# First full version of a typed GNN layer on raw engine queues: layer norm, per-type message table, indirect gather, one-hot segment sum, typed node update

A Trainium2 kernel in raw Bass, reviewed for correctness before it was run.

## The reference

~~~python
import numpy as np
import jax
import jax.numpy as jnp
def _softmax(x, axis=-1):
    return jax.nn.softmax(x, axis=axis)
def _gelu(x):
    return jax.nn.gelu(x, approximate=True)
def _silu(x):
    return jax.nn.silu(x)
def _sigmoid(x):
    return jax.nn.sigmoid(x)
def _layernorm(x, axis=-1, eps=1e-05):
    m = jnp.mean(x, axis=axis, keepdims=True)
    v = jnp.var(x, axis=axis, keepdims=True)
    return (x - m) / jnp.sqrt(v + eps)
def _scatter_add(tgt, idx, src, axis=0):
    return tgt.at[idx].add(src)
def _segment_sum(src, seg, n):
    return jax.ops.segment_sum(src, seg, n)
kernel_name = 'mk_gnn_preln_d1_gnn_r8_93fdd7'
def setup_inputs(seed: int=0):
    np.random.seed(seed)
    _w = jnp.asarray
    def _rec_inputs():
        import jax
        import jax.numpy as jnp
        _gk = jax.random.key(seed)
        x = -0.000202 + 1 * jax.random.normal(jax.random.fold_in(_gk, 1), (6250, 128), jnp.float32)
        _s = jax.random.randint(jax.random.fold_in(_gk, 2), (100000,), 0, 6250, jnp.int32)
        _d = jax.random.randint(jax.random.fold_in(_gk, 3), (100000,), 0, 6250, jnp.int32)
        _loop = jnp.arange(6250, dtype=jnp.int32)
        src = jnp.concatenate([_s, _d, _loop])
        dst = jnp.concatenate([_d, _s, _loop])
        _o = jnp.argsort(dst, stable=True)
        src = src[_o]
        dst = dst[_o]
        edge_type_3 = jax.random.randint(jax.random.fold_in(_gk, 12), (206250,), 0, 3, jnp.int32)
        node_type_3 = jax.random.randint(jax.random.fold_in(_gk, 13), (6250,), 0, 3, jnp.int32)
        return (x, src, dst, edge_type_3, node_type_3)
    x, src, dst, edge_type_3, node_type_3 = _rec_inputs()
    def _L0_gnn_setup():
        import jax, jax.numpy as jnp
        import numpy as np
        N_NODES = 6250
        N_EDGES = 100000
        D = 128
        T = 3
        NODE_IN = D + T * D
        key = jax.random.key(seed)
        ks = jax.random.split(key, 8)
        scale = 0.05
        return {'node_feature': jax.random.normal(ks[0], (N_NODES, D), jnp.float32), 'W_e': jax.random.normal(ks[1], (T, D, D), jnp.float32) * scale, 'b_e': jnp.zeros((T, D), jnp.float32), 'W_n': jax.random.normal(ks[2], (T, D, NODE_IN), jnp.float32) * scale, 'b_n': jnp.zeros((T, D), jnp.float32), 'edge_src': jax.random.randint(ks[3], (N_EDGES,), 0, N_NODES, jnp.int32), 'edge_dst': jax.random.randint(ks[4], (N_EDGES,), 0, N_NODES, jnp.int32), 'edge_type': jax.random.randint(ks[5], (N_EDGES,), 0, T, jnp.int32), 'node_type': jax.random.randint(ks[6], (N_NODES,), 0, T, jnp.int32)}
    _L0_gnn_all = _L0_gnn_setup()
    _L0_gnn_in = {k: v for k, v in _L0_gnn_all.items() if k in ('W_e', 'b_e', 'W_n', 'b_n')}
    del _L0_gnn_all
    return {'x': x, 'src': src, 'dst': dst, 'edge_type_3': edge_type_3, 'node_type_3': node_type_3, 'L0_gnn_W_e': _L0_gnn_in['W_e'], 'L0_gnn_b_e': _L0_gnn_in['b_e'], 'L0_gnn_W_n': _L0_gnn_in['W_n'], 'L0_gnn_b_n': _L0_gnn_in['b_n']}
def reference(x, src, dst, edge_type_3, node_type_3, L0_gnn_W_e, L0_gnn_b_e, L0_gnn_W_n, L0_gnn_b_n):
    import jax
    import jax.numpy as jnp
    def _L0_gnn_ref(node_feature, W_e, b_e, W_n, b_n, edge_src, edge_dst, edge_type, node_type):
        import jax, jax.numpy as jnp
        import numpy as np
        N_NODES = 6250
        N_EDGES = 100000
        D = 128
        T = 3
        NODE_IN = D + T * D
        N, Din = node_feature.shape
        n_types = W_e.shape[0]
        out_dim = W_e.shape[1]
        src = node_feature[edge_src]
        parts = [jax.nn.relu(node_feature)]
        for t in range(n_types):
            msg = jax.nn.relu(src @ W_e[t].T + b_e[t])
            msg = jnp.where((edge_type == t)[:, None], msg, jnp.zeros((), msg.dtype))
            parts.append(jax.ops.segment_sum(msg, edge_dst, num_segments=N))
        agg = jnp.concatenate(parts, axis=1)
        updated = jnp.zeros((N, out_dim), node_feature.dtype)
        for t in range(n_types):
            o = agg @ W_n[t].T + b_n[t]
            updated = jnp.where((node_type == t)[:, None], o, updated)
        return updated + node_feature
    h = jnp.maximum(_layernorm(x, axis=-1), 0.0)
    x = x + _L0_gnn_ref(h, L0_gnn_W_e, L0_gnn_b_e, L0_gnn_W_n, L0_gnn_b_n, src, dst, edge_type_3, node_type_3)
    return x
_drawn_inputs = setup_inputs
def setup_inputs(seed=0):
    import zlib
    import numpy as np
    out = dict(_drawn_inputs(seed))
    spreads = {'L0_gnn_b_e': (0.0, 0.1), 'L0_gnn_b_n': (0.0, 0.1)}
    factors = {}
    for name, (base, spread) in spreads.items():
        noise = np.random.default_rng([zlib.crc32(name.encode()), seed]).standard_normal(out[name].shape)
        drawn = base * np.exp(spread * noise) if base else spread * noise
        out[name] = jnp.asarray(drawn.astype(out[name].dtype))
    for name, factor in factors.items():
        out[name] = (out[name] * factor).astype(out[name].dtype)
    return out
~~~

## The kernel

A first version; none has passed the check yet.

The kernel normalises all nodes, multiplies them by the three edge weights and stores relu messages as a DRAM table with one row per (node, type). Edges are sorted by destination, so each group of 512 gathers its table rows and sums them with one-hot matmuls into a 32-node window of an SBUF accumulator. Further passes run for groups whose destinations span more than one window. The node update then applies the typed node weights under masks and adds `x + h`, with every engine running its own queue and hand-written semaphores ordering them.

~~~python
import concourse.bass as bass
from concourse import mybir
from contextlib import ExitStack
F32 = mybir.dt.float32
I32 = mybir.dt.int32
ALU = mybir.AluOpType
ACT = mybir.ActivationFunctionType
AX_X = mybir.AxisListType.X
P = 128
T = 3
EPS = 1e-5
TPG = 4
GE = TPG * P
SLOTS = 8
WIN = 32
WC = WIN * T
PAD_TYPE = -100000
UN = 4
def build(nc, x, src, dst, etype, ntype, w_e, b_e, w_n, b_n, out):
    N, D = x.shape
    E = src.shape[0]
    NB = -(-N // P)
    NF = N // P
    NR = N - NF * P
    G = -(-E // GE)
    GF = E // GE
    ER = E - GF * GE
    GB = -(-G // P)
    TD = T * D
    AW = max(N + WIN, NB * P) * T
    NP = D // P + T
    assert D == P and NR and ER and NB % UN == 1 and GF < GB * P
    table = nc.dram_tensor("message_table", [N, TD], F32, kind="Internal").ap()
    table_rows = table.rearrange("n (t d) -> (n t) d", t=T)
    with ExitStack() as ctx:
        def sb(name, shape, dt=F32):
            return ctx.enter_context(nc.sbuf_tensor(name, shape, dt))
        def sem(name):
            return ctx.enter_context(nc.semaphore(name))
        acc = sb("acc", [P, AW])
        xb = sb("xb", [P, NB * D])
        hT = sb("hT", [P, NB * P])
        rows = sb("rows", [P, SLOTS, TPG, D])
        onehot = sb("onehot", [P, 4, TPG, WC])
        onehot_x = sb("onehot_x", [P, TPG, WC])
        iota_w = sb("iota_w", [P, WC])
        iota_p = sb("iota_p", [P, P])
        iota_c = sb("iota_c", [P, 1])
        ident = sb("ident", [P, P])
        EW = GB * GE
        e_src, e_dst, e_typ = (acc[:, k * EW:(k + 1) * EW].rearrange("p (b j) -> p b j", b=GB).bitcast(I32)
                               for k in range(3))
        e_idx, e_key = (acc[:, k * EW:(k + 1) * EW].rearrange("p (b j) -> p b j", b=GB) for k in range(2))
        lo = sb("lo", [P, GB])
        hi = sb("hi", [P, GB])
        lo3 = sb("lo3", [P, GB])
        span = sb("span", [P, GB])
        idx = sb("idx", [P, GB * P, TPG], I32)
        key = sb("key", [P, GB * P, TPG])
        idx_now = sb("idx_now", [P, SLOTS, TPG], I32)
        key_x = sb("key_x", [P, 2, TPG])
        ctrl = sb("ctrl", [1, 2, GB * P], I32)
        span_i = sb("span_i", [1, GB * P], I32)
        we_raw = sb("we_raw", [P, T, D])
        wn_raw = sb("wn_raw", [P, T, NP * D])
        weT = sb("weT", [P, TD])
        wnT = sb("wnT", [P, NP, TD])
        be = sb("be", [P, TD])
        bn = sb("bn", [P, TD])
        nt_raw = sb("nt_raw", [P, P], I32)
        nt_f = sb("nt_f", [P, P])
        ntT = sb("ntT", [P, NB])
        mask = sb("mask", [P, T, NB])
        stats = sb("stats", [P, 2, 6])
        mv = sb("mv", [P, NB, 2])
        std = sb("std", [P, NB])
        rstd = sb("rstd", [P, NB])
        nbias = sb("nbias", [P, NB])
        eps = sb("eps", [P, 1])
        h = sb("h", [P, 4, D])
        hTs = sb("hTs", [P, 4, P])
        msum = sb("msum", [P, 2, TD])
        msg = sb("msg", [P, 4, TD])
        fin = msg
        stage = sb("stage", [P, 2, T, P])
        psT = [ctx.enter_context(nc.psum_tensor(f"psT{i}", [P, 512], F32)) for i in range(2)]
        psM = [ctx.enter_context(nc.psum_tensor(f"psM{i}", [P, 512], F32)) for i in range(2)]
        psE = [ctx.enter_context(nc.psum_tensor(f"psE{i}", [P, 512], F32)) for i in range(4)]
        edges_in = sem("edges_in")
        x_in = [sem(f"x_in{i}") for i in range(2)]
        w_in = sem("w_in")
        small_in = sem("small_in")
        consts = sem("consts")
        ident_ok = sem("ident_ok")
        pads = sem("pads")
        xpad = sem("xpad")
        acc_zero = sem("acc_zero")
        dv = sem("dv")
        w_t = sem("w_t")
        w_c = sem("w_c")
        stat = sem("stat")
        agg2 = sem("agg2")
        var_ok = sem("var_ok")
        std_ok = sem("std_ok")
        norm_ok = sem("norm_ok")
        prep_t = sem("prep_t")
        prep_c = sem("prep_c")
        key_ok = sem("key_ok")
        lo_ok = sem("lo_ok")
        ctrl_ok = sem("ctrl_ok")
        h_ok = sem("h_ok")
        h_t = sem("h_t")
        hT_ok = sem("hT_ok")
        hT_all = sem("hT_all")
        tab_mm = sem("tab_mm")
        tab_sum = sem("tab_sum")
        tab_msg = sem("tab_msg")
        xh_ok = sem("xh_ok")
        tab_out = [sem(f"tab_out{i}") for i in range(4)]
        own_st = sem("own_st")
        own_mm = sem("own_mm")
        own_rd = sem("own_rd")
        own_add = sem("own_add")
        table_in = sem("table_in")
        idx_st = sem("idx_st")
        landed = [sem(f"landed{i}") for i in range(SLOTS)]
        hot_ok = sem("hot_ok")
        grp_mm = sem("grp_mm")
        grp_add = sem("grp_add")
        xkey = sem("xkey")
        xhot_ok = sem("xhot_ok")
        x_mm = sem("x_mm")
        x_add = sem("x_add")
        fin_st = sem("fin_st")
        fin_mm = sem("fin_mm")
        fin_acc = sem("fin_acc")
        fin_ok = sem("fin_ok")
        fin_out = [sem(f"fin_out{i}") for i in range(4)]
        def blk(i):
            return bass.ds(i * D, D)
        def steps(eng, first, last, unroll, step):
            loops = (last - first) // unroll
            if loops > 1:
                with eng.Fori(0, loops) as r:
                    for s in range(unroll):
                        step(r * unroll + (first + s), (first + s) % unroll)
                done = first + loops * unroll
            else:
                done = first
            for i in range(done, last):
                step(i, i % unroll)
        XH = (NF // 2) * P
        block = ctx.enter_context(nc.Block())
        @block.sync
        def _(sp):
            def rows_of(a, b, e0, n):
                return a[0:n, b, :], e0[b * P * GE:(b * P + n) * GE].rearrange("(r j) -> r j", j=GE)
            sp.wait_ge(xpad, 1)
            sp.dma_start(xb[:, 0:XH], x[0:XH, :].rearrange("(b p) d -> p b d", p=P)).then_inc(x_in[0], 16)
            sp.dma_start(xb[:, XH:NF * D], x[XH:NF * P, :].rearrange("(b p) d -> p b d", p=P)).then_inc(x_in[1], 16)
            sp.dma_start(xb[0:NR, NF * D:NB * D], x[NF * P:N, :]).then_inc(x_in[1], 16)
            sp.wait_ge(pads, 3)
            for a, e0 in ((e_dst, dst), (e_typ, etype), (e_src, src)):
                for b in range(GB):
                    n = min(P, GF - b * P)
                    o, i = rows_of(a, b, e0, n)
                    sp.dma_start(o, i).then_inc(edges_in, 16)
                r, b = GF % P, GF // P
                sp.dma_start(a[r:r + 1, b, 0:ER], e0[GF * GE:E].rearrange("(r j) -> r j", r=1)).then_inc(edges_in, 16)
            sp.dma_start(e_dst[GF % P:GF % P + 1, GF // P, ER:GE],
                         dst[E - (GE - ER):E].rearrange("(r j) -> r j", r=1)).then_inc(edges_in, 16)
            def store(i, s):
                sp.wait_ge(tab_msg, i + 1)
                sp.dma_start(table[bass.ds(i * P, P), :], msg[:, s, :]).then_inc(tab_out[s], 16)
            steps(sp, 0, NF, UN, store)
            sp.wait_ge(tab_msg, NB)
            sp.dma_start(table[NF * P:N, :], msg[0:NR, NF % UN, :]).then_inc(tab_out[NF % UN], 16)
            def store_out(i, s):
                sp.wait_ge(fin_ok, i + 1)
                sp.dma_start(out[bass.ds(i * P, P), :], fin[:, s, 0:D]).then_inc(fin_out[s], 16)
            steps(sp, 0, NF, UN, store_out)
            sp.wait_ge(fin_ok, NB)
            sp.dma_start(out[NF * P:N, :], fin[0:NR, NF % UN, 0:D]).then_inc(fin_out[NF % UN], 16)
            for s in range(4):
                sp.wait_ge(fin_out[s], 16 * len(range(s, NB, 4)))
        @block.gpsimd
        def _(pool):
            pool.memset(xb[:, NF * D:NB * D], 0.0).then_inc(xpad, 1)
            pool.memset(e_dst[:, GB - 1, :], 0).then_inc(pads, 1)
            pool.memset(e_typ[:, GB - 1, :], PAD_TYPE).then_inc(pads, 1)
            pool.memset(e_src[:, GB - 1, :], 0).then_inc(pads, 1)
            pool.iota(iota_p[:, :], [[1, P]], base=0, channel_multiplier=0,
                      allow_small_or_imprecise_dtypes=True).then_inc(consts, 1)
            pool.iota(iota_c[:, :], [[0, 1]], base=0, channel_multiplier=1,
                      allow_small_or_imprecise_dtypes=True).then_inc(consts, 1)
            pool.iota(iota_w[:, :], [[1, WC]], base=0, channel_multiplier=0,
                      allow_small_or_imprecise_dtypes=True).then_inc(consts, 1)
            pool.memset(acc[:, 3 * EW:AW], 0.0).then_inc(acc_zero, 1)
            for s in range(4):
                pool.wait_ge(tab_out[s], 16 * len(range(s, NB, 4)))
            pool.sem_inc(table_in, 1)
            def gather(g, s):
                pool.wait_ge(idx_st, g + 1)
                pool.wait_ge(table_in, 1)
                for u in range(TPG):
                    pool.indirect_dma_start(
                        out=rows[:, s, u, :], out_offset=None, in_=table_rows,
                        in_offset=bass.IndirectOffsetOnAxis(ap=idx_now[:, s, u:u + 1], axis=0),
                    ).then_inc(landed[s], 16)
            steps(pool, 0, G, SLOTS, gather)
        @block.tensor
        def _(pe):
            n = [0]
            def t_in(bank):
                if n[0] >= 2:
                    pe.wait_ge(w_c, n[0] - 1)
                n[0] += 1
            pe.wait_ge(ident_ok, 1)
            pe.wait_ge(w_in, 32)
            for t in range(T):
                t_in(t)
                pe.transpose(psT[(n[0] - 1) % 2][:, 0:P], we_raw[:, t, :], ident[:, :]).then_inc(w_t, 1)
            for t in range(T):
                for p in range(NP):
                    t_in(t)
                    pe.transpose(psT[(n[0] - 1) % 2][:, 0:P], wn_raw[:, t, p * D:(p + 1) * D],
                                 ident[:, :]).then_inc(w_t, 1)
            pe.wait_ge(small_in, 16 * 4)
            t_in(0)
            pe.wait_ge(dv, 1)
            pe.transpose(psT[(n[0] - 1) % 2][:, 0:P], nt_f[:, :], ident[:, :]).then_inc(w_t, 1)
            def tr(i, s):
                pe.wait_ge(h_ok, i + 1)
                if not isinstance(i, int) or i >= 2:
                    pe.wait_ge(hT_ok, i - 1)
                else:
                    pe.wait_ge(w_c, n[0])
                pe.transpose(psT[s % 2][:, 0:P], h[:, s, :], ident[:, :]).then_inc(h_t, 1)
            def mm(i, s):
                pe.wait_ge(hT_ok, i + 1)
                if not isinstance(i, int) or i >= 2:
                    pe.wait_ge(tab_sum, i - 1)
                pe.matmul(psM[s % 2][:, 0:TD], hTs[:, s, :], weT[:, :], start=True, stop=True).then_inc(tab_mm, 1)
            def both(i, s):
                tr(i + 1, (s + 1) % UN)
                mm(i, s)
            tr(0, 0)
            both(0, 0)
            both(1, 1)
            steps(pe, 2, NB - 1, UN, lambda i, s: both(i, s))
            mm(NB - 1, (NB - 1) % UN)
            k = 0
            pe.wait_ge(key_ok, 1)
            for a in (e_idx, e_key):
                for b in range(GB):
                    if k >= 2:
                        pe.wait_ge(prep_c, k - 1)
                    for u in range(TPG):
                        m = pe.transpose(psE[k % 2][:, u * P:(u + 1) * P], a[:, b, u * P:(u + 1) * P], ident[:, :])
                    m.then_inc(prep_t, 1)
                    k += 1
            for a, q in ((lo3, 2), (span, 3)):
                for b in range(GB):
                    m = pe.matmul(psE[q][0:1, b * P:(b + 1) * P], a[:, b:b + 1], ident[:, :], start=True, stop=True)
                m.then_inc(prep_t, 1)
            def own(i, s):
                pe.wait_ge(own_st, i + 1)
                if not isinstance(i, int) or i >= 2:
                    pe.wait_ge(own_rd, i - 1)
                pe.matmul(psM[s % 2][:, 0:TD], stage[:, s % 2, 0, :], wnT[:, 0, :],
                          start=True, stop=True).then_inc(own_mm, 1)
            pe.wait_ge(tab_sum, NB)
            own(0, 0)
            own(1, 1)
            steps(pe, 2, NB, UN, own)
            pe.wait_ge(ctrl_ok, 2)
            passes = pe.alloc_register("passes")
            pe.reg_mov(passes, 0)
            def group(g, s):
                more = pe.value_load(ctrl[0:1, 1, bass.ds(g, 1)], min_val=0, max_val=N // WIN)
                pe.wait_ge(landed[s], (g - s) * (16 * TPG // SLOTS) + 16 * TPG)
                with pe.If(more > 0):
                    with pe.Fori(0, more) as _k:
                        pe.reg_add(passes, passes, 1)
                        c = pe.snap(passes, min_val=1)
                        pe.wait_ge(xhot_ok, c)
                        for u in range(TPG):
                            m = pe.matmul(psT[0][:, 0:WC], rows[:, s, u, :], onehot_x[:, u, :],
                                          start=(u == 0), stop=(u == TPG - 1))
                        m.then_inc(x_mm, 1)
                pe.wait_ge(hot_ok, g + 1)
                if not isinstance(g, int) or g >= 4:
                    pe.wait_ge(grp_add, g - 3)
                for u in range(TPG):
                    m = pe.matmul(psE[s % 4][:, 0:WC], rows[:, s, u, :], onehot[:, s % 4, u, :],
                                  start=(u == 0), stop=(u == TPG - 1))
                m.then_inc(grp_mm, 1)
            for g in range(SLOTS):
                group(g, g)
            steps(pe, SLOTS, G, SLOTS, group)
            def finish(i, s):
                pe.wait_ge(fin_st, i + 1)
                if not isinstance(i, int) or i >= 2:
                    pe.wait_ge(fin_acc, i - 1)
                for t in range(T):
                    m = pe.matmul(psM[s % 2][:, 0:TD], stage[:, s % 2, t, :], wnT[:, 1 + t, :],
                                  start=(t == 0), stop=(t == T - 1))
                m.then_inc(fin_mm, 1)
            pe.wait_ge(own_rd, NB)
            finish(0, 0)
            finish(1, 1)
            steps(pe, 2, NB, UN, finish)
        @block.scalar
        def _(act):
            act.dma_start(we_raw[:, :, :], w_e.rearrange("t o i -> o t i")).then_inc(w_in, 16)
            act.dma_start(wn_raw[:, :, :], w_n.rearrange("t o i -> o t i")).then_inc(w_in, 16)
            act.wait_ge(dv, 2)
            act.dma_start(nt_raw[0:NF, :], ntype[0:NF * P].rearrange("(b p) -> b p", p=P)).then_inc(small_in, 16)
            act.dma_start(nt_raw[NF:NB, 0:NR], ntype[NF * P:N].rearrange("(b p) -> b p", b=1)).then_inc(small_in, 16)
            act.dma_start(be[:, :], b_e.rearrange("(a t) o -> a (t o)", a=1).to_broadcast([P, TD])).then_inc(small_in, 16)
            act.dma_start(bn[:, :], b_n.rearrange("(a t) o -> a (t o)", a=1).to_broadcast([P, TD])).then_inc(small_in, 16)
            n = 0
            for t in range(T):
                n += 1
                act.wait_ge(w_t, n)
                act.copy(weT[:, t * D:(t + 1) * D], psT[(n - 1) % 2][:, 0:P]).then_inc(w_c, 1)
            for t in range(T):
                for p in range(NP):
                    n += 1
                    act.wait_ge(w_t, n)
                    act.copy(wnT[:, p, t * D:(t + 1) * D], psT[(n - 1) % 2][:, 0:P]).then_inc(w_c, 1)
            n += 1
            act.wait_ge(w_t, n)
            act.copy(ntT[:, :], psT[(n - 1) % 2][:, 0:NB]).then_inc(w_c, 1)
            act.wait_ge(var_ok, 1)
            act.activation(std[:, :], mv[:, :, 1], ACT.Sqrt, bias=eps[:, 0:1]).then_inc(std_ok, 1)
            def norm(i, s):
                if not isinstance(i, int) or i >= 4:
                    act.wait_ge(h_t, i - 3)
                    act.wait_ge(xh_ok, i - 3)
                act.activation(h[:, s, :], xb[:, blk(i)], ACT.Relu, scale=rstd[:, bass.ds(i, 1)],
                               bias=nbias[:, bass.ds(i, 1)]).then_inc(h_ok, 1)
            def copy_t(i, s):
                act.wait_ge(h_t, i + 1)
                if not isinstance(i, int) or i >= 4:
                    act.wait_ge(tab_mm, i - 3)
                act.copy(hTs[:, s, :], psT[s % 2][:, 0:P]).then_inc(hT_ok, 1)
            def relu(i, s):
                act.wait_ge(tab_sum, i + 1)
                if not isinstance(i, int) or i >= 4:
                    act.wait_ge(tab_out[s], (i - s) * (16 // UN))
                act.activation(msg[:, s, :], msum[:, s % 2, :], ACT.Relu).then_inc(tab_msg, 1)
            def step(i, s):
                if not isinstance(i, int) or i + 1 < NB:
                    norm(i + 1, (s + 1) % UN)
                copy_t(i, s)
                if not isinstance(i, int) or i >= 1:
                    relu(i - 1, (s - 1) % UN)
            act.wait_ge(norm_ok, 1)
            norm(0, 0)
            for i in range(5):
                step(i, i % UN)
            steps(act, 5, NB - 4, UN, step)
            for i in range(NB - 4, NB):
                step(i, i % UN)
            relu(NB - 1, (NB - 1) % UN)
            for b in range(GB):
                act.wait_ge(prep_t, b + 1)
                act.activation(idx[:, b * P:(b + 1) * P, :].rearrange("p g u -> p u g"),
                               psE[b % 2][:, :].rearrange("p (u g) -> p u g", u=TPG), ACT.Relu).then_inc(prep_c, 1)
            def stage_idx(g, s):
                act.wait_ge(prep_c, GB)
                if not isinstance(g, int) or g >= SLOTS:
                    act.wait_ge(grp_mm, g - (SLOTS - 1))
                act.copy(idx_now[:, s, :], idx[:, bass.ds(g, 1), :].rearrange("p g u -> p (g u)")).then_inc(idx_st, 1)
            for g in range(SLOTS):
                stage_idx(g, g)
            def own(i, s):
                if not isinstance(i, int) or i >= 2:
                    act.wait_ge(own_mm, i - 1)
                act.copy(stage[:, s % 2, 0, :], hT[:, blk(i)]).then_inc(own_st, 1)
            act.wait_ge(hT_all, NB)
            own(0, 0)
            own(1, 1)
            steps(act, 2, NB, UN, own)
            steps(act, SLOTS, G, SLOTS, stage_idx)
            def stage_acc(i, s):
                if not isinstance(i, int) or i >= 2:
                    act.wait_ge(fin_mm, i - 1)
                act.copy(stage[:, s % 2, :, :],
                         acc[:, bass.ds(i * (P * T), P * T)].rearrange("p (n t) -> p t n", t=T)).then_inc(fin_st, 1)
            act.wait_ge(own_mm, NB)
            act.wait_ge(grp_add, G)
            stage_acc(0, 0)
            stage_acc(1, 1)
            steps(act, 2, NB, UN, stage_acc)
        @block.vector
        def _(dve):
            c = [0]
            def link(ins):
                c[0] += 1
                ins.then_inc(dv, 1)
                dve.wait_ge(dv, c[0])
            dve.memset(nt_raw[:, :], 0)
            dve.memset(eps[:, :], EPS)
            dve.memset(stage[:, :, :, :], 0.0).then_inc(dv, 2)
            c[0] += 2
            dve.wait_ge(consts, 3)
            dve.tensor_scalar(ident[:, :], iota_p[:, :], iota_c[:, 0:1], None, ALU.is_equal).then_inc(ident_ok, 1)
            for half in range(2):
                dve.wait_ge(x_in[half], 16 * (half + 1))
                a, b = (0, NF // 2) if half == 0 else (NF // 2, NB)
                def stat_step(i, s):
                    dve.bn_stats(stats[:, s % 2, :], xb[:, blk(i)]).then_inc(stat, 1)
                    dve.wait_ge(stat, i + 1)
                    dve.bn_aggr(mv[:, bass.ds(i, 1), :].rearrange("p b k -> p (b k)"), stats[:, s % 2, :]).then_inc(agg2, 1)
                for i in range(a, b):
                    stat_step(i, i)
            dve.wait_ge(agg2, NB)
            dve.nop().then_inc(var_ok, 1)
            dve.wait_ge(std_ok, 1)
            link(dve.reciprocal(rstd[:, :], std[:, :]))
            dve.scalar_tensor_tensor(out=nbias[:, :], in0=mv[:, :, 0], scalar=-1.0, in1=rstd[:, :],
                                     op0=ALU.mult, op1=ALU.mult).then_inc(norm_ok, 1)
            dve.wait_ge(small_in, 64)
            dve.tensor_copy(nt_f[:, :], nt_raw[:, :]).then_inc(dv, 1)
            c[0] += 1
            dve.wait_ge(edges_in, 16 * (3 * (GB + 1) + 1))
            dve.tensor_reduce(lo[:, :], e_dst[:, :, :], AX_X, ALU.min)
            link(dve.tensor_reduce(hi[:, :], e_dst[:, :, :], AX_X, ALU.max))
            dve.tensor_scalar(lo3[:, :], lo[:, :], float(T), None, ALU.mult)
            dve.tensor_tensor(span[:, :], hi[:, :], lo[:, :], ALU.subtract)
            link(dve.scalar_tensor_tensor(out=e_key[:, :, :], in0=e_dst[:, :, :], scalar=float(T), in1=e_typ[:, :, :],
                                          op0=ALU.mult, op1=ALU.add))
            dve.scalar_tensor_tensor(out=e_idx, in0=e_src, scalar=float(T), in1=e_typ, op0=ALU.mult, op1=ALU.add)
            for b in range(GB):
                m = dve.tensor_scalar(e_key[:, b, :], e_key[:, b, :], lo3[:, b:b + 1], None, ALU.subtract)
            m.then_inc(key_ok, 1)
            def msg_step(i, s):
                dve.wait_ge(tab_mm, i + 1)
                if not isinstance(i, int) or i >= 2:
                    dve.wait_ge(tab_msg, i - 1)
                dve.tensor_tensor(msum[:, s % 2, :], psM[s % 2][:, 0:TD], be[:, :], ALU.add).then_inc(tab_sum, 1)
                dve.tensor_copy(hT[:, blk(i)], hTs[:, s, :]).then_inc(hT_all, 1)
                dve.tensor_tensor(xb[:, blk(i)], xb[:, blk(i)], h[:, s, :], ALU.add).then_inc(xh_ok, 1)
            msg_step(0, 0)
            msg_step(1, 1)
            steps(dve, 2, NB, UN, msg_step)
            for b in range(GB):
                dve.wait_ge(prep_t, GB + b + 1)
                dve.tensor_copy(key[:, b * P:(b + 1) * P, :].rearrange("p g u -> p u g"),
                                psE[(GB + b) % 2][:, :].rearrange("p (u g) -> p u g", u=TPG)).then_inc(prep_c, 1)
            dve.wait_ge(prep_t, 2 * GB + 2)
            dve.tensor_copy(ctrl[0:1, 0, :], psE[2][0:1, :]).then_inc(ctrl_ok, 1)
            link(dve.tensor_copy(span_i[:, :], psE[3][0:1, :]))
            shift = WIN.bit_length() - 1
            dve.tensor_scalar(ctrl[0:1, 1, :], span_i[:, :], shift, None, ALU.arith_shift_right).then_inc(ctrl_ok, 1)
            dve.wait_ge(w_c, T + T * NP + 1)
            for t in range(T):
                m = dve.tensor_scalar(mask[:, t, :], ntT[:, :], float(t), None, ALU.is_equal)
            link(m)
            def own(i, s):
                dve.wait_ge(own_mm, i + 1)
                dve.tensor_tensor(msum[:, s % 2, :], psM[s % 2][:, 0:TD], bn[:, :], ALU.add).then_inc(own_rd, 1)
                dve.wait_ge(own_rd, i + 1)
                for t in range(T):
                    dve.scalar_tensor_tensor(
                        out=xb[:, blk(i)], in0=msum[:, s % 2, t * D:(t + 1) * D], scalar=mask[:, t, bass.ds(i, 1)],
                        in1=xb[:, blk(i)], op0=ALU.mult, op1=ALU.add).then_inc(own_add, 1)
                    dve.wait_ge(own_add, 3 * i + (t + 1))
            dve.wait_ge(tab_msg, NB)
            dve.wait_ge(xh_ok, NB)
            own(0, 0)
            own(1, 1)
            steps(dve, 2, NB, UN, own)
            dve.wait_ge(prep_t, 2 * GB + 2)
            dve.memset(acc[:, 0:3 * EW], 0.0).then_inc(acc_zero, 1)
            dve.wait_ge(acc_zero, 2)
            dve.wait_ge(prep_c, 2 * GB)
            dve.wait_ge(ctrl_ok, 2)
            passes = dve.alloc_register("passes")
            at = dve.alloc_register("at")
            dve.reg_mov(passes, 0)
            hot_shape = [P, TPG, WC]
            iota_b = iota_w[:, :].unsqueeze(1).to_broadcast(hot_shape)
            def hot(g, s):
                if not isinstance(g, int) or g >= 4:
                    dve.wait_ge(grp_mm, g - 3)
                dve.tensor_tensor(onehot[:, s % 4, :, :], iota_b,
                                  key[:, bass.ds(g, 1), :].rearrange("p g u -> p (g u)").unsqueeze(2)
                                  .to_broadcast(hot_shape), ALU.is_equal).then_inc(hot_ok, 1)
            def add(g, s):
                more = dve.value_load(ctrl[0:1, 1, bass.ds(g, 1)], min_val=0, max_val=N // WIN)
                col = dve.value_load(ctrl[0:1, 0, bass.ds(g, 1)], min_val=0, max_val=(N - 1) * T)
                with dve.If(more > 0):
                    if not isinstance(g, int) or g >= 1:
                        dve.wait_ge(grp_add, g)
                    dve.tensor_copy(key_x[:, 0, :], key[:, bass.ds(g, 1), :].rearrange("p g u -> p (g u)"))
                    dve.reg_mov(at, col)
                    with dve.Fori(0, more) as _k:
                        dve.reg_add(passes, passes, 1)
                        n = dve.snap(passes, min_val=1)
                        dve.drain()
                        dve.tensor_scalar(key_x[:, 1, :], key_x[:, 0, :], float(WC), None, ALU.subtract).then_inc(xkey, 1)
                        dve.wait_ge(xkey, n)
                        dve.tensor_copy(key_x[:, 0, :], key_x[:, 1, :])
                        dve.tensor_tensor(onehot_x[:, :, :], iota_b, key_x[:, 1, :].unsqueeze(2).to_broadcast(hot_shape),
                                          ALU.is_equal).then_inc(xhot_ok, 1)
                        dve.wait_ge(x_mm, n)
                        dve.reg_add(at, at, WC)
                        there = acc[:, bass.ds(dve.snap(at, min_val=0, max_val=AW - WC), WC)]
                        dve.tensor_tensor(there, psT[0][:, 0:WC], there, ALU.add).then_inc(x_add, 1)
                        dve.wait_ge(x_add, n)
                if not isinstance(g, int) or g >= 1:
                    dve.wait_ge(grp_add, g)
                dve.wait_ge(grp_mm, g + 1)
                there = acc[:, bass.ds(col, WC)]
                dve.tensor_tensor(there, psE[s % 4][:, 0:WC], there, ALU.add).then_inc(grp_add, 1)
            def edge_step(g, s):
                if not isinstance(g, int) or g + 1 < G:
                    hot(g + 1, (s + 1) % SLOTS)
                add(g, s)
            hot(0, 0)
            for g in range(SLOTS):
                edge_step(g, g)
            steps(dve, SLOTS, G - 3, SLOTS, edge_step)
            for g in range(G - 3, G):
                edge_step(g, g % SLOTS)
            def finish(i, s):
                dve.wait_ge(fin_mm, i + 1)
                if not isinstance(i, int) or i >= 4:
                    dve.wait_ge(fin_out[s], (i - s) * (16 // UN))
                for t in range(T):
                    ins = dve.scalar_tensor_tensor(
                        out=(xb[:, blk(i)] if t < T - 1 else fin[:, s, 0:D]), in0=psM[s % 2][:, t * D:(t + 1) * D],
                        scalar=mask[:, t, bass.ds(i, 1)], in1=xb[:, blk(i)], op0=ALU.mult, op1=ALU.add)
                    ins.then_inc(fin_acc if t == T - 1 else own_add, 1)
                    if t < T - 1:
                        dve.wait_ge(own_add, 2 * i + (3 * NB + t + 1))
                    else:
                        dve.wait_ge(fin_acc, i + 1)
                        dve.nop().then_inc(fin_ok, 1)
            for i in range(4):
                finish(i, i)
            steps(dve, 4, NB, UN, finish)
_INS = ["x", "src", "dst", "edge_type_3", "node_type_3", "L0_gnn_W_e", "L0_gnn_b_e", "L0_gnn_W_n", "L0_gnn_b_n"]
def kernel(**inputs):
    import numpy as _np
    import concourse.bacc as _bacc
    from concourse import mybir as _mybir
    from concourse.bass_utils import run_bass_kernel_spmd as _run
    nc = _bacc.Bacc("TRN2", target_bir_lowering=False, num_devices=1)
    arrays, args = {}, []
    for name in _INS:
        a = _np.ascontiguousarray(inputs[name])
        arrays[f"in_{name}_dram"] = a
        args.append(nc.dram_tensor(f"in_{name}_dram", a.shape, _mybir.dt.from_np(a.dtype), kind="ExternalInput").ap())
    shape = _np.shape(inputs["x"])
    out = nc.dram_tensor("out_dram", shape, _mybir.dt.float32, kind="ExternalOutput").ap()
    build(nc, *args, out)
    r = _run(nc, [arrays], core_ids=[0])
    return r.results[0]["out_dram"]
~~~

## The check

The check is the build for the chip, then a run in the instruction-level simulator with its race detector on. The run must end, and the outputs must be finite and agree with the reference within bounds. The ways it can end:

A. it passes
B. a data race: two accesses to the same memory (SBUF, PSUM or DRAM) that nothing orders, a PSUM bank conflict among them
C. a semaphore race: a wait that different increments can meet, or an increment or clear that is not ordered with a wait and can change what the wait sees
D. deadlock or hang: instructions wait on each other for ever, whether the build finds the cycle, the simulator stops, or the run times out
E. NaN or inf turns up in an output or on the way
F. wrong values: finite, but they differ from the reference by more than the check allows
G. a read of memory that was never written or still holds another tile's data, or an access out of bounds
H. the build refuses the kernel: no space, an operand or instruction that the hardware rules do not allow, or a check of the builder such as low-precision accumulation
I. the chip stops the program with an error

## The review, before the run

Sizes: N=6250, NB=49, NF=48, NR=106, G=403, GF=402, ER=426, GB=4, EW=2048, AW=18846.

**Least trusted place: `nt_f`, the node types on their way to `ntT` and `mask`.**
- The tensor queue does `pe.wait_ge(dv, 1)` and then transposes `nt_f[:, :]`.
- The first increment of `dv` is `dve.memset(stage[:, :, :, :], 0.0).then_inc(dv, 2)`, at the top of the vector queue. The wait is therefore met by a memset.
- `dve.tensor_copy(nt_f[:, :], nt_raw[:, :]).then_inc(dv, 1)` takes `dv` from 3 to 4. It comes after `link(dve.reciprocal(...))`, which follows `dve.wait_ge(std_ok, 1)`.
- `std_ok` comes from the scalar queue's Sqrt. That queue first waits for `w_t` = 16 (3 + 12 + 1), and the sixteenth increment is the `nt_f` transpose itself.
- So the read always happens before the write, on every schedule. The chain PE, ACT, DVE orders them, so this is not a data race.
- Raising the wait to 4 would make a cycle. The copy has to move ahead of the `std_ok` wait as well.
- `nt_f` has no other writer, so the transpose reads never-written SBUF, which the simulator holds as NaN. `act.copy(ntT...)` then carries NaN out of PSUM.
- If nothing stopped there, `is_equal` against 0, 1 and 2 would give an all-zero mask. The output would be the finite but wrong `x + h`.

**Second doubt: `prep_c` has two incrementing engines.**
- ACT drains prep groups 0..3 and DVE drains groups 4..7.
- PE group 5 waits for `prep_c` ≥ 4 before reusing `psE[1]`. Three ACT increments plus DVE's group 4 would meet that wait while ACT still reads group 3.
- ACT's `wait_ge(prep_c, GB)` is exposed to the same mix.
- The likely timing puts ACT first, and this comes after the `nt_f` read.

**Checked and found safe**
- SBUF: about 211.7 KB per partition with padding, against about 212,800 usable bytes. PSUM: 2 + 2 + 4 tensors of one bank each.
- Edge load: memsets reach `pads` 3 before the DMAs, and DVE waits for all 16·16 = 256. The tail repeats the last 86 destinations, so min and max hold. PAD_TYPE makes keys negative, and Relu clamps the indices to 0.
- Weight transposes: `t_in` waits for copy k−2 before `psT[k%2]` is written again.
- `hTs`: DVE also reads it for `hT`, and `copy_t` waits only on `tab_mm`. The preceding `norm(j+1)` waits for `xh_ok` ≥ j−2, which covers `msg_step(j-4)`; for j=48, step 47 covers it.
- `h`, `msum`, `psM`: guarded by `h_t` with `xh_ok`, by `tab_msg`, and by `tab_sum`.
- `msg`: `(i - s) * 4` equals 16 per earlier store. Pool waits for 13, 12, 12 and 12 stores before the gather.
- Gather slots: `landed[s]` reaches 64 per trip. `stage_idx` waits for `grp_mm` ≥ g−7, freeing `rows` and `idx_now`.
- `onehot` and `psE` four-deep reuse: guarded by `grp_mm` ≥ g−3 and `grp_add` ≥ g−3.
- `acc`: the vector memset waits for `prep_t` 10; the largest window end is 18843. Consecutive overlapping adds wait on `grp_add`.
- Extra passes: 512 edges at about 33 per node span about 16 nodes, so `more` should stay 0.
- Finish: `own_add` starts at 147 and gains 2 per block. `fin` aliases `msg`, but all table stores are ordered before it through the gather.
- Queue orders show no other cycle.
- Algebra: h ≥ 0, so `relu(h)` is h. The accumulator layout (n, t) matches `stage` and `wnT`.

**Build risk:** `xb[:, 0:XH]` is [128, 3072] against a source of [128, 24, 128].

The remaining question is how the stale `nt_f` is reported: as NaN, as an unwritten read, or only as wrong output.

A 0.01, B 0.04, C 0.04, D 0.01, E 0.41, F 0.13, G 0.27, H 0.08, I 0.01

Forecast: E

## The result

The version produced NaN or inf.

~~~text
NonfiniteError: psT1 has 6272 nan elements, 100%
~~~

## The repair

A later version passed the same check. Against the failing version:

~~~diff
--- before.py
+++ after.py
@@ -92,6 +92,7 @@
         small_in = sem("small_in")
         consts = sem("consts")
         ident_ok = sem("ident_ok")
+        types_ok = sem("types_ok")
         pads = sem("pads")
         xpad = sem("xpad")
         acc_zero = sem("acc_zero")
@@ -104,7 +105,8 @@
         std_ok = sem("std_ok")
         norm_ok = sem("norm_ok")
         prep_t = sem("prep_t")
-        prep_c = sem("prep_c")
+        idx_c = sem("idx_c")
+        key_c = sem("key_c")
         key_ok = sem("key_ok")
         lo_ok = sem("lo_ok")
         ctrl_ok = sem("ctrl_ok")
@@ -121,7 +123,6 @@
         own_mm = sem("own_mm")
         own_rd = sem("own_rd")
         own_add = sem("own_add")
-        table_in = sem("table_in")
         idx_st = sem("idx_st")
         landed = [sem(f"landed{i}") for i in range(SLOTS)]
         hot_ok = sem("hot_ok")
@@ -198,10 +199,14 @@
             pool.memset(acc[:, 3 * EW:AW], 0.0).then_inc(acc_zero, 1)
             for s in range(4):
                 pool.wait_ge(tab_out[s], 16 * len(range(s, NB, 4)))
-            pool.sem_inc(table_in, 1)
+            due = pool.alloc_register("due")
+            pool.reg_mov(due, 1)
             def gather(g, s):
-                pool.wait_ge(idx_st, g + 1)
-                pool.wait_ge(table_in, 1)
+                if isinstance(g, int):
+                    pool.wait_ge(idx_st, g + 1)
+                else:
+                    pool.wait_ge(idx_st, pool.snap(due, min_val=1))
+                    pool.reg_add(due, due, 1)
                 for u in range(TPG):
                     pool.indirect_dma_start(
                         out=rows[:, s, u, :], out_offset=None, in_=table_rows,
@@ -225,9 +230,8 @@
                     t_in(t)
                     pe.transpose(psT[(n[0] - 1) % 2][:, 0:P], wn_raw[:, t, p * D:(p + 1) * D],
                                  ident[:, :]).then_inc(w_t, 1)
-            pe.wait_ge(small_in, 16 * 4)
             t_in(0)
-            pe.wait_ge(dv, 1)
+            pe.wait_ge(types_ok, 1)
             pe.transpose(psT[(n[0] - 1) % 2][:, 0:P], nt_f[:, :], ident[:, :]).then_inc(w_t, 1)
             def tr(i, s):
                 pe.wait_ge(h_ok, i + 1)
@@ -253,8 +257,10 @@
             pe.wait_ge(key_ok, 1)
             for a in (e_idx, e_key):
                 for b in range(GB):
-                    if k >= 2:
-                        pe.wait_ge(prep_c, k - 1)
+                    if k >= GB + 2:
+                        pe.wait_ge(key_c, k - GB - 1)
+                    elif k >= 2:
+                        pe.wait_ge(idx_c, k - 1)
                     for u in range(TPG):
                         m = pe.transpose(psE[k % 2][:, u * P:(u + 1) * P], a[:, b, u * P:(u + 1) * P], ident[:, :])
                     m.then_inc(prep_t, 1)
@@ -273,6 +279,7 @@
             own(0, 0)
             own(1, 1)
             steps(pe, 2, NB, UN, own)
+            pe.wait_ge(key_c, GB)
             pe.wait_ge(ctrl_ok, 2)
             passes = pe.alloc_register("passes")
             pe.reg_mov(passes, 0)
@@ -367,9 +374,9 @@
             for b in range(GB):
                 act.wait_ge(prep_t, b + 1)
                 act.activation(idx[:, b * P:(b + 1) * P, :].rearrange("p g u -> p u g"),
-                               psE[b % 2][:, :].rearrange("p (u g) -> p u g", u=TPG), ACT.Relu).then_inc(prep_c, 1)
+                               psE[b % 2][:, :].rearrange("p (u g) -> p u g", u=TPG), ACT.Relu).then_inc(idx_c, 1)
             def stage_idx(g, s):
-                act.wait_ge(prep_c, GB)
+                act.wait_ge(idx_c, GB)
                 if not isinstance(g, int) or g >= SLOTS:
                     act.wait_ge(grp_mm, g - (SLOTS - 1))
                 act.copy(idx_now[:, s, :], idx[:, bass.ds(g, 1), :].rearrange("p g u -> p (g u)")).then_inc(idx_st, 1)
@@ -407,6 +414,8 @@
             c[0] += 2
             dve.wait_ge(consts, 3)
             dve.tensor_scalar(ident[:, :], iota_p[:, :], iota_c[:, 0:1], None, ALU.is_equal).then_inc(ident_ok, 1)
+            dve.wait_ge(small_in, 64)
+            dve.tensor_copy(nt_f[:, :], nt_raw[:, :]).then_inc(types_ok, 1)
             for half in range(2):
                 dve.wait_ge(x_in[half], 16 * (half + 1))
                 a, b = (0, NF // 2) if half == 0 else (NF // 2, NB)
@@ -422,9 +431,6 @@
             link(dve.reciprocal(rstd[:, :], std[:, :]))
             dve.scalar_tensor_tensor(out=nbias[:, :], in0=mv[:, :, 0], scalar=-1.0, in1=rstd[:, :],
                                      op0=ALU.mult, op1=ALU.mult).then_inc(norm_ok, 1)
-            dve.wait_ge(small_in, 64)
-            dve.tensor_copy(nt_f[:, :], nt_raw[:, :]).then_inc(dv, 1)
-            c[0] += 1
             dve.wait_ge(edges_in, 16 * (3 * (GB + 1) + 1))
             dve.tensor_reduce(lo[:, :], e_dst[:, :, :], AX_X, ALU.min)
             link(dve.tensor_reduce(hi[:, :], e_dst[:, :, :], AX_X, ALU.max))
@@ -449,7 +455,7 @@
             for b in range(GB):
                 dve.wait_ge(prep_t, GB + b + 1)
                 dve.tensor_copy(key[:, b * P:(b + 1) * P, :].rearrange("p g u -> p u g"),
-                                psE[(GB + b) % 2][:, :].rearrange("p (u g) -> p u g", u=TPG)).then_inc(prep_c, 1)
+                                psE[(GB + b) % 2][:, :].rearrange("p (u g) -> p u g", u=TPG)).then_inc(key_c, 1)
             dve.wait_ge(prep_t, 2 * GB + 2)
             dve.tensor_copy(ctrl[0:1, 0, :], psE[2][0:1, :]).then_inc(ctrl_ok, 1)
             link(dve.tensor_copy(span_i[:, :], psE[3][0:1, :]))
@@ -476,7 +482,7 @@
             dve.wait_ge(prep_t, 2 * GB + 2)
             dve.memset(acc[:, 0:3 * EW], 0.0).then_inc(acc_zero, 1)
             dve.wait_ge(acc_zero, 2)
-            dve.wait_ge(prep_c, 2 * GB)
+            dve.wait_ge(key_c, GB)
             dve.wait_ge(ctrl_ok, 2)
             passes = dve.alloc_register("passes")
             at = dve.alloc_register("at")
@@ -493,11 +499,11 @@
                 more = dve.value_load(ctrl[0:1, 1, bass.ds(g, 1)], min_val=0, max_val=N // WIN)
                 col = dve.value_load(ctrl[0:1, 0, bass.ds(g, 1)], min_val=0, max_val=(N - 1) * T)
                 with dve.If(more > 0):
-                    if not isinstance(g, int) or g >= 1:
-                        dve.wait_ge(grp_add, g)
                     dve.tensor_copy(key_x[:, 0, :], key[:, bass.ds(g, 1), :].rearrange("p g u -> p (g u)"))
                     dve.reg_mov(at, col)
                     with dve.Fori(0, more) as _k:
+                        if not isinstance(g, int) or g >= 1:
+                            dve.wait_ge(grp_add, g)
                         dve.reg_add(passes, passes, 1)
                         n = dve.snap(passes, min_val=1)
                         dve.drain()
~~~

## Which parts matter

Each of these was run through the same check:

- only the part of the repair at lines 124 to 204 (from `table_in = sem("table_in")`) of the failing version: produced NaN or inf, as before
- the repair without its part at lines 124 to 204 (from `table_in = sem("table_in")`) of the failing version: passed the check

## Why

**The fault.** The tensor queue guards its last setup transpose with `pe.wait_ge(dv, 1)` and then reads `nt_f[:, :]`. The semaphore `dv` is a shared counter of the vector queue, and its first increment does not come from a write of `nt_f`: `dve.memset(stage[:, :, :, :], 0.0).then_inc(dv, 2)`. That memset alone meets the wait. The other guard, `pe.wait_ge(small_in, 16 * 4)`, shows that `nt_raw`, `be` and `bn` were loaded, not that `nt_f` was written.

The only writer of `nt_f` is `dve.tensor_copy(nt_f[:, :], nt_raw[:, :]).then_inc(dv, 1)`. It raises `dv` from 3 to 4, and in vector order it follows `dve.wait_ge(std_ok, 1)`. `std_ok` comes from the scalar queue's Sqrt, which follows the `ntT` copy, and that copy waits for `w_t` to reach 16. The counts are 3 edge-weight transposes, 12 node-weight transposes and 1 of `nt_f`. The sixteenth increment is therefore the faulty read itself, so the read precedes the write on every schedule.

**How the message arises.** The simulator fills unwritten SBUF with NaN, so the transpose writes NaN into `psT[(n[0] - 1) % 2]`. With `n[0]` = 16 this is `psT[1]`. The scalar queue then runs `act.copy(ntT[:, :], psT[(n - 1) % 2][:, 0:NB])`, which reads 128 × 49 = 6272 elements. The message says `psT1 has 6272 nan elements, 100%`: bank, count and share all fit. The weight copies from that bank would have read 128 × 128 elements.

**What cures it.** The repair adds `types_ok`. It replaces the tensor wait with `pe.wait_ge(types_ok, 1)`, and the copy now raises that semaphore alone. The copy also moves to just after `ident`, before the statistics. Both halves are needed by the code. A wait for the copy at its old place would deadlock:
- In tensor order the wait stands before the sixteenth `w_t` increment.
- In scalar order the wait for that increment stands before `std_ok`.
- In vector order the wait for `std_ok` stands before the copy.

This is a cure, since the value is now written before it is read. Dropping the tensor queue's `small_in` wait is harmless, because the vector queue waits for `small_in` 64 before the copy. Dropping `c[0] += 1` keeps the `link` count in step.

**What has nothing to do with it.** The change to `table_in` and the `due` register is ruled out by the runs. Alone it left the NaN, and the repair without it passed.

The split of `prep_c` into `idx_c` and `key_c`, the new `pe.wait_ge(key_c, GB)` and the `grp_add` wait moved inside the `Fori` touch no path to `nt_f`. The first increment of `prep_c` needs `key_ok`, which the vector queue raises only after `std_ok`, hence after the failing copy.

**Not settled.** The `types_ok` lines alone were not run. Whether the shared `prep_c` or the old place of the `grp_add` wait would have failed the check next is not shown.

## On a chip

By the code, yes: the early wait is met on a chip too, so the transpose takes whatever bytes `nt_f` holds before the copy, and the masks that select each node's type follow from them. The result would be wrong or right by accident of leftover data, probably with no error. This rests on the code's order alone; no chip run is shown.

## The review in hindsight

The review named the cause and the letter. The deciding step was to ask which increment meets `pe.wait_ge(dv, 1)`, rather than accept that the semaphore is also raised by the `nt_f` copy. Counting `dv` from 2 through 3 to 4 settled it.

It then followed `std_ok` back to the sixteenth `w_t` increment. This showed that the read comes first on every schedule, so the fault is not a data race. The same chain gave the right warning that raising the wait alone makes a cycle and that the copy must move, as the repair does.

The choice between NaN and an unwritten read was left as a close call, and the message settles it at the PSUM read. The doubt about `prep_c` matches a part of the repair, but no run shows that it would have failed.

## What to carry to other kernels

When several instructions of one queue raise the same semaphore, write down its value after each of them and ask which one a foreign wait of `>= 1` really waits for. Give a value that another engine reads its own semaphore, raised by the instruction that writes it. Before raising a wait that is too low, trace whether the producer itself depends on the waiter; here the producer had to move as well.
